# A change to a kernel

A Trainium2 kernel in Tile. Each change is traced through the code before it is run; then its result is given, and at the end why.

## The inputs

From the reference program:

~~~python
kernel_name = 'mk_conv_preact_d4_conv_nchw384_5d5402'
~~~

The reference program's inputs, by name, type and shape:

~~~text
x: float32 [8, 384, 32, 32]
L0_conv_w_qkv: float32 [1152, 384]
L0_conv_w_proj: float32 [384, 384]
L0_conv_b_proj: float32 [384]
L1_conv_offset_w3: float32 [18, 128, 3, 3]
L1_conv_offset_b3: float32 [18]
L1_conv_dw_w3: float32 [128, 3, 3]
L1_conv_pw_w3: float32 [128, 128, 1, 1]
L1_conv_pw_b3: float32 [128]
L1_conv_offset_w5: float32 [50, 128, 5, 5]
L1_conv_offset_b5: float32 [50]
L1_conv_dw_w5: float32 [128, 5, 5]
L1_conv_pw_w5: float32 [128, 128, 1, 1]
L1_conv_pw_b5: float32 [128]
L1_conv_offset_w7: float32 [98, 128, 7, 7]
L1_conv_offset_b7: float32 [98]
L1_conv_dw_w7: float32 [128, 7, 7]
L1_conv_pw_w7: float32 [128, 128, 1, 1]
L1_conv_pw_b7: float32 [128]
L1_conv_fc1_w: float32 [24, 384, 1, 1]
L1_conv_fc2_w: float32 [384, 24, 1, 1]
L2_conv_w_qkv: float32 [384, 1152]
L2_conv_temperature: float32 [1, 8, 1, 1]
L2_conv_w_out: float32 [384, 384]
L2_conv_b_out: float32 [384]
L3_conv_lk_w: float32 [384, 1, 13, 13]
L3_conv_obn: float32 [4, 384]
L3_conv_w5: float32 [384, 1, 5, 5]
L3_conv_w7a: float32 [384, 1, 7, 7]
L3_conv_w7b: float32 [384, 1, 7, 7]
L3_conv_w3a: float32 [384, 1, 3, 3]
L3_conv_w3b: float32 [384, 1, 3, 3]
L3_conv_w3c: float32 [384, 1, 3, 3]
L3_conv_br_bn: float32 [6, 4, 384]
~~~

## The kernel

This version passes the check below. Parts that the changes do not touch are left out, as marked.

~~~python
import heapq
from contextlib import ExitStack
import concourse.bass as bass
import concourse.tile as tile
from concourse import mybir
from concourse._compat import with_exitstack
F32 = mybir.dt.float32
I32 = mybir.dt.int32
AF = mybir.ActivationFunctionType
ALU = mybir.AluOpType
AX = mybir.AxisListType
PSUM = bass.MemoryType.PSUM
DRAM = bass.MemoryType.DRAM
P = 128
B = 8
C = 384
CT = 3
H = W = 32
N = H * W
HALF = 512
# ... lines 21 to 25 left out
PAIRS = HEADS // 2
HP = 2 * HD
KS = (3, 5, 7)
PAD = 3
PW = H + 2 * PAD
TAP0 = (0, 9, 34)
QCH = N // P
class Cells:
    def __init__(self, ks, th, tw, up, down, left, right, groups):
        self.ks, self.th, self.tw = ks, th, tw
        self.up, self.down, self.left, self.right = up, down, left, right
        self.groups = groups
        self.wy, self.wx = th + up + down, tw + left + right
        self.q = self.wy * self.wx
        self.base = H + ks - 1
        self.ny, self.nx = -(-self.base // th), -(-self.base // tw)
        self.quads = -(-self.base // QUAD)
        self.cols = tw * (self.nx - 1) + self.wx
        self.pieces = {3: 4, 5: 2, 7: 1}[ks]
        self.pm = P // self.pieces if self.pieces > 1 else 2 * ks * ks
        self.pn = N // self.pieces
    def kx_range(self, quad):
        return max(0, QUAD * quad - (W - 1)), min(self.ks - 1, QUAD * quad + QUAD - 1)
    def cells_of(self, quad):
        n = QUAD // self.tw
        return range(quad * n, min((quad + 1) * n, self.nx))
    def rows_of(self, k0, k1):
        return k0 // self.th, (H - 1 + k1) // self.th
# ... lines 54 to 60 stand in the diff
WMAX = max(max(c.wy, c.wx) for c in CELLS)
SGAP = 16
PADL = 8
OQUADS = max(c.quads + (c.ks - 1) // QUAD for c in CELLS)
# ... lines 65 to 75 stand in the diff
PITCH = W + RL
BAND = (KL - 1) * PITCH + W
HLEN = 768
HMID = 383
# ... lines 80 to 82 left out
K_ID, K_NQ, K_ONE, K_G1, K_MASK, K_TAP, K_IOTA, K_MID, K_MAX, K_END = 0, 128, 137, 138, 234, 330, 333, 349, 352, 376
@with_exitstack
def kernel_body(ctx: ExitStack, tc: tile.TileContext, t, out):
    nc = tc.nc
    mm = nc.tensor.matmul
    cpool = ctx.enter_context(tc.tile_pool(name="consts", bufs=1))
    small = ctx.enter_context(tc.tile_pool(name="small", bufs=2))
    dpool = ctx.enter_context(tc.tile_pool(name="scratch", bufs=1, space=DRAM))
    cst = cpool.tile([P, K_END], F32, tag="cst", name="cst")
    nc.sync.dma_start(cst, t["cst"])
    g2 = cpool.tile([NG, C], F32, tag="g2", name="g2")
    nc.sync.dma_start(g2, t["g2"])
    ident = cst[:, K_ID : K_ID + P]
# ... lines 96 to 101 stand in the diff
            images[r, i] = dpool.tile([g.cols, g.wy, g.ny, P], F32, tag=f"im{r}{i}", name=f"im{r}{i}")
    def clear(zeros):
        for (r, _), im in images.items():
            g = CELLS[r]
            cols, wy, ny, _ = im.shape
            x0 = g.left + g.ks // 2
            top = g.up + g.ks // 2
            rows = im.rearrange("x w y c -> (x w) (y c)")
# ... lines 110 to 132 left out
        st = small.tile([P, CT, 2, 6], F32, tag="st", name=f"st_{name}")
# ... lines 134 to 139 left out
        at = 8
# ... lines 141 to 162 left out
    def normalize(dst, src, mr, c, rows=slice(None)):
# ... lines 164 to 172 left out
    with tc.tile_pool(name="l3w", bufs=1) as wp:
# ... lines 174 to 188 left out
        rs, _ = scales("bn3")
# ... lines 190 to 210 left out
    def layer0():
        with tc.tile_pool(name="l0w", bufs=1) as wp, tc.tile_pool(name="l0", bufs=1) as sp, tc.tile_pool(
            name="l0s", bufs=6, space=PSUM
        ) as pscore, tc.tile_pool(name="l0a", bufs=1, space=PSUM) as pav:
# ... lines 215 to 222 left out
            bo = wp.tile([P, CT], F32, tag="bo", name="bo0")
            nc.scalar.dma_start(bo, t["bo0"])
            att = sp.tile([P, PAIRS, N], F32, tag="att", name="att")
            nc.vector.memset(att, 0.0)
            va = sp.tile([P, QCH, HEADS, HA], F32, tag="va", name="va")
# ... lines 228 to 233 stand in the diff
                state["x", b] = xb
            halves = [slice(h * HALF, (h + 1) * HALF) for h in range(2)]
# ... lines 236 to 316 left out
            def finish(b):
                xb = state.pop(("x", b))
                for c in range(CT):
                    for h, hs in enumerate(halves):
                        po = pscore.tile([P, HALF], F32, tag="s", name=f"po_{b}_{c}_{h}")
                        for g in range(PAIRS):
                            mm(po, lhsT=wo[:, g, c * P : (c + 1) * P], rhs=att[:, g, hs], start=(g == 0), stop=(g == PAIRS - 1))
                        nc.vector.scalar_tensor_tensor(xb[:, c, hs], po, bo[:, c : c + 1], xb[:, c, hs], ALU.add, ALU.add)
                nc.sync.dma_start(rows_of(x1[b]), xb)
                nc.vector.tensor_copy(mr1[:, b], group_stats(xb, pscore, "s", f"1_{b}", HALF))
# ... lines 327 to 330 left out
            for i in range(len(todo) + 1):
                if i == 1:
                    tc.keep_in_program_order(nc.vector.memset(zeros, 0.0))
                    cleared = clear(zeros)
# ... lines 335 to 340 stand in the diff
                    values(now[0])
                for n in range(QCH):
# ... lines 343 to 363 left out
    def layer1(x2):
        with tc.tile_pool(name="l1w", bufs=1) as wp, tc.tile_pool(name="l1", bufs=2) as sp, tc.tile_pool(
            name="l1v", bufs=1, space=PSUM
        ) as pv, tc.tile_pool(name="l1m", bufs=1, space=PSUM) as pm, tc.manual_schedule():
            pw = wp.tile([P, CT, P], F32, tag="pw", name="pw1")
            nc.scalar.dma_start(pw, t["pw1"])
            pb = wp.tile([P, CT], F32, tag="pb", name="pb1")
            nc.scalar.dma_start(pb, t["pb1"])
            fc1 = wp.tile([P, CT, C // 16], F32, tag="fc1", name="fc1")
            nc.scalar.dma_start(fc1, t["fc1"])
            fc2 = wp.tile([C // 16, C], F32, tag="fc2", name="fc2")
            nc.scalar.dma_start(fc2, t["fc2"])
            dw = wp.tile([P, sum(k * k for k in KS)], F32, tag="dw", name="dw1")
# ... lines 377 to 393 stand in the diff
            ssize = max((k1 + 1 - k0) * g.ks * P for g in CELLS for k0, k1 in g.groups)
            for i in range(3):
                s = wp.tile([P, ssize + 2 * SGAP], F32, tag=f"s{i}", name=f"s{i}")
                nc.gpsimd.memset(s, 0.0)
                weights.append(s)
            for i in range(3):
                v = pv.tile([P, HALF], F32, tag=f"v{i}", name=f"v{i}")
                nc.vector.memset(v, 0.0)
# ... lines 402 to 416 stand in the diff
                i0, i1 = g.rows_of(k0, k1)
                size = (k1 + 1 - k0) * g.ks * (i1 + 1 - i0) * g.th * QUAD * len(quads)
                zsize[i % 2] = max(zsize[i % 2], size)
            zs = [wp.tile([P, n], F32, tag=f"z{i}", name=f"z{i}") for i, n in enumerate(zsize)]
            pieces = [(i, q) for i, task in enumerate(tasks) for q in task[2]]
            def taps_of(p):
                i, q = pieces[p]
                b, r, _, k0, k1 = tasks[i]
                lo, hi = CELLS[r].kx_range(q)
# ... lines 426 to 433 left out
            def ky_of(r, y, k0, k1):
                y0 = y * CELLS[r].th
                return max(k0, y0 - (H - 1)), min(k1, y0 + CELLS[r].th - 1)
            def cost_of(p, bank):
                b, r, q, k0, k1, lo, hi = taps_of(p)
                g = CELLS[r]
                x, y, n = bank
                total = 0.0
                for j in range(n):
# ... lines 443 to 467 stand in the diff
                g = CELLS[r]
                if u == 0:
                    load_image(0)
                    for _ in range(AHEAD):
# ... lines 472 to 497 stand in the diff
                        row = g.up + g.ks // 2 + j
                        places = []
                        for w in range(row % g.th, g.wy, g.th):
                            at = (row - w) // g.th
                            use = [n for n in rows if 0 <= n + at < g.ny]
# ... lines 503 to 506 left out
                        for w, copies, use in places:
                            dst = im[g.left + g.ks // 2, w, use[0] + (row - w) // g.th, :]
                            src = xT[W * j : W * (j + 1), use[0] - n0, :]
                            size = len(use) * P
                            nc.sync.dma_start(
                                bass.AP(
                                    tensor=dst.tensor,
                                    offset=dst.offset,
                                    ap=[[g.wy * g.ny * P, W], [(g.th * g.ny - 1) * P, copies], [1, size]],
# ... lines 516 to 556 stand in the diff
                b, r = units[u]
                g = CELLS[r]
                ks, n2 = g.ks, 2 * g.ks * g.ks
                nc.vector.tensor_reduce(
                    viol[:n2, CT * b + r : CT * b + r + 1],
# ... lines 562 to 565 left out
                )
                yield
# ... lines 568 to 579 stand in the diff
                        off[:n2, :, x0 : x0 + QUAD * n].rearrange("p y (m x) -> p m y x", x=g.tw),
                    )
                    if c == min(QUAD, ks) - 1:
                        owner["off"] = "read"
# ... lines 584 to 598 stand in the diff
                                    continue
                                j = qs[0] - i - ms[0]
                                n = len(qs)
                                src = ps[:, j * n2 : (j + n) * n2].rearrange("p (q y x a) -> p q x y a", q=n, y=ks, x=ks)
                                nc.vector.tensor_tensor(
                                    pt[:, qs[0] : qs[0] + n, :, kx, :].rearrange("p q a y -> p q y a"),
                                    src[:, :, kx],
# ... lines 606 to 614 stand in the diff
                b, r, q, k0, k1, lo, hi = taps_of(p)
                g = CELLS[r]
                nk, nky = hi + 1 - lo, k1 + 1 - k0
                taps = nk * nky
                if step == 0:
                    h = sp.tile([P, HSIZE], F32, tag="h", name=f"h_{p}", bufs=3)
                    assert units.index((b, r)) in placed
                    pt = state["pos", units.index((b, r))]
                    at = 0
                    for a, w in enumerate((g.wy, g.wx)):
                        dst = h[:, at : at + taps * w].rearrange("p (x y w) -> p x y w", x=nk, y=nky)
# ... lines 626 to 642 left out
                        at += taps * w
                    state["h", p] = h
                    return
                h = state["h", p][:, : taps * (g.wy + g.wx)]
                if step == 1:
                    nc.scalar.activation(h, h, AF.Abs)
                else:
                    nc.scalar.activation(h, h, AF.Relu, bias=1.0, scale=-1.0)
            def product(p, x):
                b, r, q, k0, k1, lo, hi = taps_of(p)
                g = CELLS[r]
                nk, nky = hi + 1 - lo, k1 + 1 - k0
                h = state["h", p]
                hy = h[:, x * nky * g.wy :][:, : nky * g.wy].rearrange("p (y w) -> p y w", y=nky)
                hx = h[:, nk * nky * g.wy + x * nky * g.wx :][:, : nky * g.wx].rearrange("p (y w) -> p y w", y=nky)
                st = sp.tile([P, TSIZE], F32, tag="st", name=f"st_{p}_{x}", bufs=3)
                st = st[:, : nky * g.q].rearrange("p (y q) -> p y q", y=nky)
                shape = [P, nky, g.wx, g.wy]
                nc.vector.tensor_tensor(
                    st.rearrange("p y (u w) -> p y u w", u=g.wx),
                    hx.unsqueeze(3).to_broadcast(shape),
                    hy.unsqueeze(2).to_broadcast(shape),
                    ALU.mult,
                )
                state["st", p, x] = st
            def chunks_of(p):
                b, r, q, k0, k1, lo, hi = taps_of(p)
                n = (hi + 1 - lo) * (k1 + 1 - k0)
                m = -(-n // 4)
                ends = [n * (j + 1) // m for j in range(m)]
                return [range(a, z) for a, z in zip([0] + ends, ends)]
            def turned(p, chunk):
                b, r, q, k0, k1, lo, hi = taps_of(p)
                g = CELLS[r]
                nky = k1 + 1 - k0
                ps = pm.tile([P, HALF], F32, tag="t", name=f"pt_{p}_{chunk[0]}", bufs=2)
                for j, k in enumerate(chunk):
                    x, y = divmod(k, nky)
                    nc.tensor.transpose(ps[: g.q, j * P : (j + 1) * P], state["st", p, x][:, y, :], ident)
                assert owner.get(("s", p % 3), p) in (p, "read"), (p, owner)
                owner["s", p % 3] = p
                at = SGAP + chunk[0] * P
                n = len(chunk) * P
                nc.scalar.activation(weights[p % 3][: g.q, at : at + n], ps[: g.q, :n], AF.Identity)
            def load_patches(c):
# ... lines 688 to 691 left out
                row = g.ny * P
# ... lines 693 to 766 left out
                acc = sp.tile([P, H, W], F32, tag="acc", name=f"acc_{b}_{r}")
                nc.gpsimd.memset(acc, 0.0)
                state["acc", b, r] = acc
            def end(b, r):
# ... lines 771 to 781 left out
                if r == 0:
                    state["se", b] = small.tile([P, CT, 2], F32, tag="se", name=f"se_{b}")
                se = state["se", b]
# ... lines 785 to 794 stand in the diff
                if not ending or r == 0:
                    nc.sync.dma_start(state["od", b][r * P : (r + 1) * P, :], acc)
                yield 1
                nc.vector.tensor_tensor(se[:, r, 0:1], half[:, 0:1], half[:, 1:2], ALU.add)
                nc.vector.tensor_reduce(se[:, r, 1:2], acc, AX.X, ALU.max)
                if r < CT - 1:
                    return
# ... lines 802 to 826 stand in the diff
                        nc.vector.scalar_tensor_tensor(late[c], o, gate[:, c : c + 1], late[c], ALU.mult, ALU.add)
                        nc.sync.dma_start(x2[b, c * P : (c + 1) * P, :], late[c])
                    return
                for c in range(CT):
                    for h in range(2):
                        hs = slice(h * HALF, (h + 1) * HALF)
                        yield 1
                        xs = sp.tile([P, HALF], F32, tag="xr", name=f"xr1_{b}_{c}_{h}", bufs=1)
                        nc.sync.dma_start(xs, x1[b, c * P : (c + 1) * P, hs])
                        o = sp.tile([P, HALF], F32, tag="or", name=f"or_{b}_{c}_{h}", bufs=1)
                        nc.sync.dma_start(o, state["od", b][c * P : (c + 1) * P, hs])
# ... lines 838 to 843 stand in the diff
            iota = cst[:, K_IOTA : K_IOTA + WMAX]
            events, tails = [], []
            def at(time, run):
                events.append((time, len(events), run))
            banks = [banks_of(p) for p in range(len(pieces))]
            costs = [[cost_of(p, bank) for bank in banks[p]] for p in range(len(pieces))]
# ... lines 850 to 860 left out
            for p in range(len(pieces)):
                b, r, q, k0, k1, lo, hi = taps_of(p)
                n = starts[p]
                for j, bank in enumerate(banks[p]):
                    key = b, r, bank[0]
# ... lines 866 to 870 left out
                    n += costs[p][j] * sizes[p] / sum(costs[p])
            for c, key in enumerate(columns):
                time = first_use[key] - XLEAD
                if c >= XBUFS:
                    time = max(time, last_use[columns[c - XBUFS]] + 0.001)
                assert time < first_use[key]
                at(time, lambda c=c: load_patches(c))
            firsts = {}
            for p in range(len(pieces)):
                b, r, q, k0, k1, lo, hi = taps_of(p)
                chunks = chunks_of(p)
                before = starts[p - 1] if p else starts[p] - 10.0
                least = starts[p - 2] if p > 1 else -1e9
                span = starts[p] - before
                made, nky = 0, k1 + 1 - k0
                for j, chunk in enumerate(chunks):
                    time = max(before - MARGIN + span * j / len(chunks), least + 0.001 * (j + 1))
                    if j == 0:
                        firsts[p] = time
                        for step, lead in enumerate(HLEADS):
                            at(time - lead, lambda p=p, step=step: hats(p, step))
                    while made <= chunk[-1] // nky:
                        at(time - PLEAD, lambda p=p, x=made: product(p, x))
                        made += 1
                    at(time, lambda p=p, chunk=chunk: turned(p, chunk))
            for i in range(len(tasks)):
                b, r, quads, k0, k1 = tasks[i]
                made = accumulations(i)
                t1 = ends[i + 1] if i + 1 < len(tasks) else 2 * ends[i] - begins[i]
# ... lines 900 to 908 left out
            for p, (i, q) in enumerate(pieces):
                first_of.setdefault(tasks[i][:2], p)
            due = [min(firsts[first_of[u]] - HLEADS[0] - 17.0, starts[first_of[u]]) for u in units]
            work = []
# ... lines 913 to 919 stand in the diff
            points, at_u = [(due[0] - work[0], 0.0), (due[0], total[1])], 0
            while at_u < len(units) - 1:
                x0, y0 = points[-1]
                best = max(range(at_u + 1, len(units)), key=lambda u: ((total[u + 1] - y0) / (due[u] - x0), u))
# ... lines 924 to 933 left out
            def add(time, run):
                nonlocal count
                count += 1
                heapq.heappush(heap, (time, count, run))
# ... lines 938 to 964 left out
    def layer1_any(x2):
        with tc.tile_pool(name="l1x", bufs=1) as xpool, tc.tile_pool(name="l1w", bufs=1) as wp, tc.tile_pool(name="l1", bufs=2) as sp, tc.tile_pool(
            name="l1d", bufs=2, space=DRAM
        ) as dp, tc.tile_pool(name="l1acc", bufs=2, space=PSUM) as pacc, tc.tile_pool(
# ... lines 969 to 975 left out
            grid = wp.tile([2 * KS[-1] ** 2, N], F32, tag="grid", name="grid")
# ... lines 977 to 979 left out
            pb = wp.tile([P, CT], F32, tag="pb", name="pb1")
# ... lines 981 to 983 left out
            fc2 = wp.tile([C // 16, C], F32, tag="fc2", name="fc2")
# ... lines 985 to 992 left out
            xp = wp.tile([P, PW, PW], F32, tag="xp", name="xp")
# ... lines 994 to 1008 left out
                xT = sp.tile([P, QCH, P], F32, tag="xT", name=f"xT_{b}_{r}")
# ... lines 1010 to 1039 left out
                    state["acc", b, r] = pacc.tile([P, N], F32, tag="acc", name=f"acc_{b}_{r}")
# ... lines 1041 to 1066 left out
                nc.vector.tensor_copy(acc, state["acc", b, r])
# ... lines 1068 to 1083 left out
                hid = small.tile([nh, 2], F32, tag="hid", name=f"hid_{b}")
# ... lines 1085 to 1094 left out
                gate = small.tile([P, CT], F32, tag="gate", name=f"gate_{b}")
# ... lines 1096 to 1111 left out
    def layers23(x2, x3):
# ... lines 1113 to 1130 left out
        with tc.tile_pool(name="l3x", bufs=1) as xpool:
# ... lines 1132 to 1134 left out
    def layer2(x2, x3, take, spread):
        with tc.tile_pool(name="l2w", bufs=1) as wp, tc.tile_pool(name="l2", bufs=2) as sp, tc.tile_pool(
            name="l2a", bufs=7, space=PSUM
        ) as pa, tc.tile_pool(
# ... lines 1139 to 1148 left out
            tmp = wp.tile([HP, PAIRS], F32, tag="tmp", name="temp2")
# ... lines 1150 to 1158 left out
            def at(time, run):
                count[0] += 1
                heapq.heappush(heap, (time, count[0], run))
# ... lines 1162 to 1177 left out
                st = small.tile([P, CT, 2, 6], F32, tag="st", name=f"st_{name}")
# ... lines 1179 to 1232 left out
                xT = sp.tile([P, QCH, C], F32, tag="xT", name=f"xT2_{b}", bufs=1)
# ... lines 1234 to 1273 left out
            def product(b, i):
                gr = state["gr", b]
                if i == 0:
                    state["tq", b] = sp.tile([P, CT, C], F32, tag="tq", name=f"tq_{b}", bufs=1)
                    state["wt", b] = sp.tile([P, CT, 2, C], F32, tag="wt", name=f"wt_{b}", bufs=1)
                for r in range(CT):
                    ps = pa.tile([P, HALF], F32, tag="a", name=f"pq2_{b}_{i}_{r}")
                    for c in range(CT):
                        mm(
                            ps[:, :C],
                            lhsT=gr[:, c, r * P : (r + 1) * P],
                            rhs=wqk[:, c, i * C : (i + 1) * C],
                            start=(c == 0),
                            stop=(c == CT - 1),
                        )
                    if i == 0:
                        nc.scalar.activation(state["tq", b][:, r], ps[:, :C], AF.Identity)
                    nc.vector.tensor_tensor(state["wt", b][:, r, i], ps[:, :C], wqk[:, r, i * C : (i + 1) * C], ALU.mult)
                    yield CT * C / 600
# ... lines 1293 to 1326 left out
                nc.vector.tensor_scalar(rn, state["pn", b][:HP, lo:hi], NORM_EPS * NORM_EPS, None, ALU.max)
# ... lines 1328 to 1333 left out
                a = sp.tile([HP, PAIRS, HP], F32, tag="at", name=f"at_{b}")
# ... lines 1335 to 1429 left out
                xT = sp.tile([P, Q4, H, B], F32, tag="xT", name=f"xT3_{c}")
                for b in range(B):
                    xs = sp.tile([P, N], F32, tag="xs", name=f"xs3_{c}_{b}", bufs=3)
# ... lines 1433 to 1490 left out
        pf = pp.tile([P, P], F32, tag="pf", name="pflag")
# ... lines 1492 to 1503 left out
    cst = np.zeros((P, K_END), np.float32)
# ... lines 1505 to 1508 left out
    cst[[0, 64], K_ONE] = 1.0
# ... lines 1510 to 1515 left out
    for r, ks in enumerate(KS):
# ... lines 1517 to 1521 left out
        half = np.where(np.arange(2 * c.ks**2) % 2 == 0, (c.up + c.down) / 2, (c.left + c.right) / 2)
# ... lines 1523 to 1529 left out
    grid = np.zeros((2 * KS[-1] ** 2, N), np.float32)
# ... lines 1531 to 1555 left out
    for r, ks in enumerate(KS):
# ... lines 1557 to 1602 left out
~~~

## The check

Each version is built for the chip and then run in the instruction-level simulator with its race detector on. The run must end, and the outputs must be finite and agree with the reference within bounds. A version can fail by a data race, a semaphore race, a deadlock, NaN or inf, wrong values, a read of memory that it has not written, or a refusal by the build. The simulator fills memory that was never written with NaN and refuses most reads of bytes that still belong to an earlier tile. Tile gives a tile its slot at its first write; tiles of one tag take their slots in the order in which the code first writes them, while other ready work may be reordered; a deadlock over slots is found when the kernel is built.

## Change 1, to the kernel above

~~~diff
--- before.py
+++ after.py
@@ -54,7 +54,7 @@
 QUAD = 4
 CELLS = (
     Cells(3, 4, 4, 3, 3, 3, 4, ((0, 2),)),
-    Cells(5, 4, 4, 3, 3, 3, 4, ((0, 4),)),
+    Cells(5, 4, 4, 3, 3, 3, 4, ((0, 2), (3, 4))),
     Cells(7, 3, 2, 5, 4, 4, 4, ((0, 3), (4, 6))),
 )
 STRIP = 2
@@ -65,11 +65,32 @@
 OPITCH = 48
 WCH = 4
 AHEAD = 2
+PLANE = (0, 20, 38, 57)
+PSIDE = (17, 16, 16)
+PLACE = ((1, 2), (0, 1))
+def phase(ks, kind, i):
+    f = (7 - ks) // 2
+    js = ((2 * i,), (2 * i + 1,), (2 * i, 2 * i + 1))[kind]
+    return [j - f for j in js if 0 <= j - f < ks]
+def jobs_of(ks):
+    taps = [[i for i in range(4) if phase(ks, kind, i)] for kind in range(3)]
+    made = []
+    for tx in range(3):
+        for group in {3: ((0, 1, 2),), 5: ((1, 2), (0,)), 7: ((0,), (1,), (2,))}[ks]:
+            lists = [[(iy, ix) for iy in taps[ty] for ix in taps[tx]] for ty in group]
+            steps = []
+            for k in range(max(map(len, lists))):
+                steps += [(j, ty, *lists[j][k], k == 0, k == len(lists[j]) - 1) for j, ty in enumerate(group) if k < len(lists[j])]
+            made.append((tx, group, steps))
+    return made
+JOBS = [jobs_of(ks) for ks in KS]
+SLOTS = [sum(len(steps) for _, _, steps in jobs) for jobs in JOBS]
 HLEADS = (7.0, 4.5, 3.0)
 PLEAD = 2.0
 MARGIN = 2.5
 XLEAD = 14.0
 XBUFS = 4
+WFEW = 11
 NORM_EPS = 1e-12
 KL = 13
 RL = KL // 2
@@ -96,6 +117,9 @@
     g1 = cst[:, K_G1 : K_G1 + CT * NG].rearrange("p (c g) -> p c g", c=CT)
     x1 = dpool.tile([B, C, N], F32, tag="x1", name="x1")
     mr1 = cpool.tile([P, B, CT, 2], F32, tag="mr1", name="mr1")
+    phases = [
+        dpool.tile([P, SLOTS[r], g.pm], F32, tag=f"phases{r}", name=f"phases{r}") for r, g in enumerate(CELLS)
+    ]
     images = {}
     for r, g in enumerate(CELLS):
         for i in range(2):
@@ -228,6 +252,26 @@
             nc.vector.memset(va[:, :, :, 0:1], 1.0)
             zeros = sp.tile([P, max(g.ny * P for g in CELLS)], F32, tag="zeros", name="zeros")
             state = {}
+            def sums(r):
+                g = CELLS[r]
+                ow = sp.tile([P, g.ks, g.ks, g.pm], F32, tag="ow", name=f"ow_{r}")
+                tc.keep_in_program_order(nc.vector.memset(ow[:, 0, 0, 0:1], 0.0))
+                nc.gpsimd.dma_start(ow, t[f"ow{r}"])
+                slots = [(ty, tx, iy, ix) for tx, _, steps in JOBS[r] for _, ty, iy, ix, _, _ in steps]
+                for at in range(0, len(slots), WFEW):
+                    some = slots[at : at + WFEW]
+                    made = sp.tile([P, WFEW, CELLS[-1].pm], F32, tag="wf", name=f"wf_{r}_{at}", bufs=2)
+                    made = made.rearrange("p k o -> p (k o)")[:, : len(some) * g.pm].rearrange("p (k o) -> p k o", k=len(some))
+                    for k, (ty, tx, iy, ix) in enumerate(some):
+                        terms = [ow[:, y, x, :] for y in phase(g.ks, ty, iy) for x in phase(g.ks, tx, ix)]
+                        dst = made[:, k, :]
+                        if len(terms) == 1:
+                            nc.gpsimd.tensor_copy(dst, terms[0])
+                        else:
+                            nc.gpsimd.tensor_tensor(dst, terms[0], terms[1], ALU.add)
+                        for term in terms[2:]:
+                            nc.gpsimd.tensor_tensor(dst, dst, term, ALU.add)
+                    nc.gpsimd.dma_start(phases[r][:, at : at + len(some)], made)
             def load(b):
                 xb = sp.tile([P, CT, N], F32, tag="xb", name=f"x0_{b}", bufs=3)
                 nc.sync.dma_start(xb, rows_of(t["x"][b]))
@@ -335,6 +379,8 @@
                 elif i > 1:
                     tc.keep_in_program_order(nc.vector.memset(zeros[:, 0:1], 0.0))
                     next(cleared, None)
+                if i in (3, 5, 7):
+                    sums((i - 3) // 2)
                 ahead = todo[i] if i < len(todo) else None
                 now = todo[i - 1] if i else None
                 if now and now[1] == 0:
@@ -377,17 +423,19 @@
             nc.scalar.dma_start(dw, t["dw1c"])
             om, place = [], []
             for r, g in enumerate(CELLS):
-                o = wp.tile([g.pieces * g.pm, 1], F32, tag=f"om{r}", name=f"om{r}")
-                nc.scalar.dma_start(o, t[f"om{r}"])
-                nc.vector.tensor_tensor(o, o, cst[: g.pieces * g.pm, K_MID + r : K_MID + r + 1], ALU.add)
+                o = wp.tile([g.pieces * g.pm, 3], F32, tag=f"om{r}", name=f"om{r}")
+                nc.scalar.dma_start(o[:, 0:1], t[f"om{r}"])
+                nc.vector.tensor_tensor(o[:, 0:1], o[:, 0:1], cst[: g.pieces * g.pm, K_MID + r : K_MID + r + 1], ALU.add)
+                nc.vector.tensor_tensor(o[:, 1:2], o[:, 0:1], o[:, 0:1], ALU.add)
+                nc.vector.tensor_tensor(o[:, 2:3], o[:, 1:2], o[:, 1:2], ALU.add)
                 om.append(o)
                 pl = wp.tile([P, g.ks, 2], F32, tag=f"pl{r}", name=f"pl{r}")
                 nc.scalar.dma_start(pl, t[f"place{r}"])
                 place.append(pl)
             nc.vector.memset(viol, 0.0)
-            xp = wp.tile([P, PW, PW], F32, tag="xp", name="xp")
-            nc.vector.memset(xp, 0.0)
-            inner = xp[:, PAD : PAD + H, PAD : PAD + W]
+            side = PLANE[-1]
+            planes = wp.tile([P, side, side], F32, tag="xp", name="xp")
+            nc.vector.memset(planes, 0.0)
             off = wp.tile([P, H, OPITCH], F32, tag="off", name="off")
             nc.vector.memset(off, 0.0)
             weights, sums = [], []
@@ -402,15 +450,33 @@
                 sums.append(v)
             owner = {}
             placed = set()
+            held = []
+            def spare(name, *steps):
+                while len(held) > 1:
+                    finish(held[0])
+                made = pm.tile([P, HALF], F32, tag="m", name=name, bufs=2)
+                held.append([(lambda step=step: step(made)) for step in steps])
+                return made, held[-1]
+            def advance(item):
+                if item:
+                    item.pop(0)()
+                if not item and any(item is x for x in held):
+                    held[:] = [x for x in held if x is not item]
+            def finish(item):
+                while any(item is x for x in held):
+                    advance(item)
             state = {}
             turn = [0]
             units = [(b, r) for b in range(B) for r in range(CT)]
             tasks = []
             for b, r in units:
                 g = CELLS[r]
-                for q0 in range(0, g.quads, STRIP):
+                edges = list(range(0, g.quads, STRIP))
+                if len(g.groups) == 1 and len(edges) % 2:
+                    edges.pop()
+                for q0, q1 in zip(edges, edges[1:] + [g.quads]):
                     for k0, k1 in g.groups:
-                        tasks.append((b, r, tuple(range(q0, min(q0 + STRIP, g.quads))), k0, k1))
+                        tasks.append((b, r, tuple(range(q0, q1)), k0, k1))
             zsize = [0, 0]
             for i, (b, r, quads, k0, k1) in enumerate(tasks):
                 g = CELLS[r]
@@ -443,25 +509,23 @@
                     a, z = ky_of(r, y + j, k0, k1)
                     total += max(4 * (hi + 1 - lo) * (z + 1 - a) * g.th * g.tw / 2.4, 214) + 6
                 return total / 1e3
+            def tap_cost(r, n):
+                return 4 * 270 / 2400 / n
             def load_image(u):
                 b, r = units[u]
-                state["xs", u] = sp.tile([P, N], F32, tag="tmp", name=f"xs1_{u}")
+                state["xs", u] = sp.tile([P, N], F32, tag="tmp", name=f"xs1_{u}", bufs=1)
                 nc.sync.dma_start(state["xs", u], x1[b, r * P : (r + 1) * P, :])
-            def weights_of(u):
-                g = CELLS[units[u][1]]
-                nh = max(1, g.pn // HALF)
-                return [(h, ky, kx) for h in range(nh) for ky in range(g.ks) for kx in range(0, g.ks, WCH)]
-            chunks_w = [(u, *w) for u in range(len(units)) for w in weights_of(u)]
+            chunks_w = [(u, w) for u in range(len(units)) for w in range(0, SLOTS[units[u][1]], WCH)]
             loaded = {}
             def load_weights():
                 if len(loaded) < len(chunks_w):
-                    u, h, ky, kx = key = chunks_w[len(loaded)]
-                    b, r = units[u]
+                    u, w = key = chunks_w[len(loaded)]
+                    r = units[u][1]
                     g = CELLS[r]
-                    m = min(WCH, g.ks - kx)
-                    cw = sp.tile([P, WCH * CELLS[-1].pm], F32, tag="cw", name=f"cw_{u}_{h}_{ky}_{kx}", bufs=AHEAD + 1)
+                    m = min(WCH, SLOTS[r] - w)
+                    cw = sp.tile([P, WCH * CELLS[-1].pm], F32, tag="cw", name=f"cw_{u}_{w}", bufs=AHEAD + 1)
                     cw = cw[:, : m * g.pm].rearrange("p (k o) -> p k o", k=m)
-                    nc.sync.dma_start(cw, t[f"ow{r}"][:, ky, kx : kx + m])
+                    nc.sync.dma_start(cw, phases[r][:, w : w + m])
                     loaded[key] = cw
             def image(u):
                 b, r = units[u]
@@ -472,26 +536,36 @@
                         load_weights()
                 xs = state.pop(("xs", u))
                 normalize(xs, xs, mr1[:, b], r)
-                if u + 1 < len(units):
-                    load_image(u + 1)
                 yield 1.0
-                nc.scalar.activation(inner, xs.rearrange("p (h w) -> p h w", h=H), AF.Identity)
+                grid = xs.rearrange("p (h w) -> p h w", h=H)
+                for ty, (py, sy) in enumerate(PLACE):
+                    rows = planes[:, PLANE[ty] + sy : PLANE[ty] + sy + 16]
+                    for tx, (px, sx) in enumerate(PLACE):
+                        nc.scalar.activation(rows[:, :, PLANE[tx] + sx : PLANE[tx] + sx + 16], grid[:, py::2, px::2], AF.Identity)
+                    at = PLANE[2] + 1
+                    nc.gpsimd.tensor_tensor(rows[:, :, at : at + 16], grid[:, py::2, 0::2], grid[:, py::2, 1::2], ALU.add)
+                    yield 0.3
+                row = [planes[:, PLANE[ty] + sy : PLANE[ty] + sy + 16] for ty, sy in ((0, 2), (1, 1), (2, 1))]
+                nc.gpsimd.tensor_tensor(row[2], row[0], row[1], ALU.add)
                 yield 0.3
                 im = images[r, b % 2]
                 px = g.th * W
                 for n0 in range(0, -(-N // px), 4):
                     chunks = range(n0, min(n0 + 4, -(-N // px)))
-                    pt = pm.tile([P, HALF], F32, tag="m", name=f"pt_{u}_{n0}", bufs=2).rearrange("p (n c) -> p n c", c=P)
+                    xT = sp.tile([P, 4, P], F32, tag="xT", name=f"xT_{u}_{n0}", bufs=1)
+                    full = [n for n in chunks if (n + 1) * px <= N]
+                    def evacuate(pt, xT=xT, chunks=chunks, full=full):
+                        pt = pt.rearrange("p (n c) -> p n c", c=P)
+                        for m, k in ((px, len(full)), (N % px, len(chunks) - len(full))):
+                            if m and k:
+                                at = 0 if m == px else len(full)
+                                nc.scalar.activation(xT[:m, at : at + k, :], pt[:m, at : at + k, :], AF.Identity)
+                    pt, item = spare(f"pt_{u}_{n0}", evacuate)
                     for n in chunks:
                         m = min(px, N - n * px)
-                        nc.tensor.transpose(pt[:m, n - n0, :], xs[:, n * px : n * px + m], ident)
+                        nc.tensor.transpose(pt[:m, (n - n0) * P : (n - n0 + 1) * P], xs[:, n * px : n * px + m], ident)
                     yield 0.5
-                    xT = sp.tile([P, 4, P], F32, tag="xT", name=f"xT_{u}_{n0}")
-                    full = [n for n in chunks if (n + 1) * px <= N]
-                    for m, k in ((px, len(full)), (N % px, len(chunks) - len(full))):
-                        if m and k:
-                            at = 0 if m == px else len(full)
-                            nc.scalar.activation(xT[:m, at : at + k, :], pt[:m, at : at + k, :], AF.Identity)
+                    finish(item)
                     yield 0.5
                     for j in range(g.th):
                         rows = [n for n in chunks if g.th * n + j < H]
@@ -516,41 +590,77 @@
                                 ),
                                 bass.AP(tensor=src.tensor, offset=src.offset, ap=[src.ap[0], [0, copies], [1, size]]),
                             )
-                    yield 0.5
+                    yield 2.0
+                if u + 1 < len(units):
+                    load_image(u + 1)
             def offsets(u):
                 b, r = units[u]
                 g = CELLS[r]
-                ks, n2 = g.ks, 2 * g.ks * g.ks
-                n = min(g.pn, HALF)
-                rows = H // g.pieces
-                for h in range(max(1, g.pn // HALF)):
-                    po = pm.tile([P, HALF], F32, tag="c", name=f"po1_{u}_{h}")
-                    for ky in range(ks):
-                        for kx in range(ks):
-                            k = kx % WCH
-                            if k == 0:
-                                load_weights()
-                                cw = loaded[u, h, ky, kx]
-                            y, x = PAD - ks // 2 + ky, PAD - ks // 2 + kx
-                            for i in range(g.pieces):
-                                y0 = y + i * rows + h * n // W
-                                mm(
-                                    po[i * g.pm : (i + 1) * g.pm, :n],
-                                    lhsT=cw[:, k, :],
-                                    rhs=xp[:, y0 : y0 + n // W, x : x + W],
-                                    start=(ky == 0 and kx == 0),
-                                    stop=(ky == ks - 1 and kx == ks - 1),
-                                )
-                            yield 4 * n / 2400
-                    assert owner.get("off", u) in (u, "read")
-                    owner["off"] = u
-                    for i in range(g.pieces):
-                        y0 = i * rows + h * n // W
+                n2 = 2 * g.ks * g.ks
+                few = {3: 100, 5: 4, 7: 2}[g.ks]
+                assert u == 0 or u - 1 in placed
+                half = sp.tile([P, OSIZE], F32, tag="oc", name=f"eo_{u}")
+                half = half[:n2, : 2 * H * 17].rearrange("p (t y x) -> p t y x", t=2, x=17)
+                slot = 0
+                for tx, group, steps in JOBS[r]:
+                    cols = PSIDE[tx]
+                    if group[0] == JOBS[r][0][1][0]:
+                        three = sp.tile([P, 3, 17, 17], F32, tag="pr", name=f"pr_{u}_{tx}", bufs=1)[:n2]
+                    po = pm.tile([P, HALF], F32, tag="c", name=f"po1_{u}_{tx}_{group[0]}")
+                    cost, made = 0.0, 0
+                    for j, ty, iy, ix, start, stop in steps:
+                        k = slot % WCH
+                        if k == 0:
+                            load_weights()
+                        cw = loaded[u, slot - k]
+                        rows = PSIDE[ty]
+                        y, x = PLANE[ty] + iy, PLANE[tx] + ix
+                        mm(
+                            po[j * g.pm : (j + 1) * g.pm, : rows * cols],
+                            lhsT=cw[:, k, :],
+                            rhs=planes[:, y : y + rows, x : x + cols],
+                            start=start,
+                            stop=stop,
+                        )
+                        slot += 1
+                        cost += tap_cost(r, len(group))
+                        made += 1
+                        if made == few * len(group):
+                            yield cost
+                            cost, made = 0.0, 0
+                    if made:
+                        yield cost
+                    for j, ty in enumerate(group):
+                        rows = PSIDE[ty]
+                        weight = (1, 0, 2)[ty] * (1, 0, 2)[tx]
+                        bias = {}
+                        if weight:
+                            k = (1, 2, 4).index(weight)
+                            bias = {"bias": om[r][j * g.pm : j * g.pm + n2, k : k + 1]}
                         nc.scalar.activation(
-                            off[:n2, y0 : y0 + n // W, PADL : PADL + W],
-                            po[i * g.pm : i * g.pm + n2, :n].rearrange("p (y x) -> p y x", x=W),
+                            three[:, ty, :rows, :cols],
+                            po[j * g.pm : j * g.pm + n2, : rows * cols].rearrange("p (y x) -> p y x", x=cols),
                             AF.Identity,
-                            bias=om[r][i * g.pm : i * g.pm + n2],
+                            **bias,
+                        )
+                    yield 0.3
+                    if group[-1] != JOBS[r][-1][1][-1]:
+                        continue
+                    a, b_, c_ = (three[:, ty, :16, :cols] for ty in range(3))
+                    sub = half[:, tx % 2, :, :cols]
+                    nc.gpsimd.tensor_tensor(sub[:, 0::2], a, b_, ALU.add)
+                    nc.gpsimd.tensor_tensor(c_, c_, b_, ALU.subtract)
+                    nc.gpsimd.tensor_tensor(sub[:, 1::2], c_, three[:, 0, 1:17, :cols], ALU.subtract)
+                    if tx == 1:
+                        assert owner.get("off", u) in (u, "read")
+                        owner["off"] = u
+                        nc.gpsimd.tensor_tensor(
+                            off[:n2, :, PADL : PADL + W : 2], half[:, 0, :, :16], half[:, 1, :, :16], ALU.add
+                        )
+                        nc.gpsimd.tensor_tensor(half[:, 1, :, :16], half[:, 1, :, :16], half[:, 0, :, 1:17], ALU.add)
+                    if tx == 2:
+                        nc.gpsimd.tensor_tensor(
+                            off[:n2, :, PADL + 1 : PADL + W : 2], half[:, 0, :, :16], half[:, 1, :, :16], ALU.subtract
                         )
                     yield 0.3
             def positions(u):
@@ -568,12 +678,12 @@
                 pt = sp.tile([P, g.quads, 2, ks, ks], F32, tag=f"pos{r}", name=f"pos_{u}", bufs=1)
                 state["pos", u] = pt
                 few = HALF // n2
-                later = []
+                last = []
                 for c in range(min(QUAD, ks)):
                     kxs = range(c, ks, QUAD)
                     lo = 1 - len(kxs)
                     n = g.quads - lo
-                    oc = sp.tile([P, OQUADS * P], F32, tag="oc", name=f"oc_{u}_{c}")
+                    oc = sp.tile([P, OSIZE], F32, tag="oc", name=f"oc_{u}_{c}")
                     x0 = PADL + QUAD * lo - c
                     nc.gpsimd.tensor_copy(
                         oc[:n2, : n * P].rearrange("p (m y x) -> p m y x", y=H, x=g.tw),
@@ -584,15 +694,7 @@
                     yield 1.5
                     for m0 in range(lo, g.quads, few):
                         ms = range(m0, min(m0 + few, g.quads))
-                        ps = pm.tile([P, HALF], F32, tag="m", name=f"ps_{u}_{c}_{m0}", bufs=2)
-                        for j, m in enumerate(ms):
-                            nc.tensor.transpose(
-                                ps[:, j * n2 : (j + 1) * n2], oc[:n2, (m - lo) * P : (m + 1 - lo) * P], ident[:n2, :n2]
-                            )
-                        yield
-                        while later:
-                            later.pop(0)()
-                        def add(ps=ps, ms=ms, kxs=kxs):
+                        def add(ps, ms=ms, kxs=kxs):
                             for i, kx in enumerate(kxs):
                                 qs = [m + i for m in ms if 0 <= m + i < g.quads]
                                 if not qs:
@@ -606,9 +708,17 @@
                                     place[r].unsqueeze(1).to_broadcast([P, n, ks, 2]),
                                     ALU.add,
                                 )
-                        later.append(add)
-                while later:
-                    later.pop(0)()
+                        ps, item = spare(f"ps_{u}_{c}_{m0}", add)
+                        for j, m in enumerate(ms):
+                            nc.tensor.transpose(
+                                ps[:, j * n2 : (j + 1) * n2], oc[:n2, (m - lo) * P : (m + 1 - lo) * P], ident[:n2, :n2]
+                            )
+                        last.append(item)
+                        yield
+                        while len(last) > 1:
+                            finish(last.pop(0))
+                for item in last:
+                    finish(item)
                 placed.add(u)
                 yield
             def hats(p, step):
@@ -785,10 +895,12 @@
                 half = small.tile([P, 2], F32, tag="half", name=f"half_{b}_{r}")
                 for h in range(2):
                     hs = slice(h * HALF, (h + 1) * HALF)
-                    po = pm.tile([P, HALF], F32, tag="m", name=f"pp_{b}_{r}_{h}", bufs=2)
+                    def point(po, h=h, hs=hs):
+                        nc.scalar.activation(acc[:, hs], po, AF.Identity, bias=pb[:, r : r + 1], accum_out=half[:, h : h + 1])
+                    po, item = spare(f"pp_{b}_{r}_{h}", point)
                     mm(po, lhsT=pw[:, r, :], rhs=acc[:, hs], start=True, stop=True)
                     yield 1
-                    nc.scalar.activation(acc[:, hs], po, AF.Identity, bias=pb[:, r : r + 1], accum_out=half[:, h : h + 1])
+                    finish(item)
                     yield 1
                 if r == 0:
                     state["od", b] = dpool.tile([C, N], F32, tag="od", name=f"od_{b}", bufs=2)
@@ -802,25 +914,29 @@
                 nc.vector.tensor_scalar(se[:, :, 0], se[:, :, 0], 1.0 / N, None, ALU.mult)
                 yield 1
                 nh = C // 16
-                pf = pm.tile([P, HALF], F32, tag="m", name=f"pf_{b}", bufs=2)
+                hid = small.tile([nh, 2], F32, tag="hid", name=f"hid_{b}")
+                gate = small.tile([P, CT], F32, tag="gate", name=f"gate_{b}")
+                def hidden(pf):
+                    nc.vector.tensor_scalar(hid, pf[:nh, 0:2], 0.0, None, ALU.max)
+                def outer(pf):
+                    for c in range(CT):
+                        for i in range(2):
+                            mm(
+                                pf[:, 8 + c : 9 + c],
+                                lhsT=fc2[:, c * P : (c + 1) * P],
+                                rhs=hid[:, i : i + 1],
+                                start=(i == 0),
+                                stop=(i == 1),
+                            )
+                def gates(pf):
+                    nc.scalar.activation(gate, pf[:, 8 : 8 + CT], AF.Sigmoid)
+                pf, item = spare(f"pf_{b}", hidden, outer, gates)
                 for c in range(CT):
                     mm(pf[:nh, 0:2], lhsT=fc1[:, c, :], rhs=se[:, c, :], start=(c == 0), stop=(c == CT - 1))
-                yield 1
-                hid = small.tile([nh, 2], F32, tag="hid", name=f"hid_{b}")
-                nc.vector.tensor_scalar(hid, pf[:nh, 0:2], 0.0, None, ALU.max)
-                yield 1
-                for c in range(CT):
-                    for i in range(2):
-                        mm(
-                            pf[:, 8 + c : 9 + c],
-                            lhsT=fc2[:, c * P : (c + 1) * P],
-                            rhs=hid[:, i : i + 1],
-                            start=(i == 0),
-                            stop=(i == 1),
-                        )
-                yield 1
-                gate = small.tile([P, CT], F32, tag="gate", name=f"gate_{b}")
-                nc.scalar.activation(gate, pf[:, 8 : 8 + CT], AF.Sigmoid)
+                for _ in range(3):
+                    yield 1
+                    advance(item)
+                finish(item)
                 if ending:
                     for c in range(CT):
                         o = state["map", c] if c else late[CT]
@@ -838,6 +954,7 @@
                         yield 6
                         nc.vector.scalar_tensor_tensor(xs, o, gate[:, c : c + 1], xs, ALU.mult, ALU.add)
                         nc.sync.dma_start(x2[b, c * P : (c + 1) * P, hs], xs)
+            OSIZE = max(OQUADS * P, 2 * H * 17)
             HSIZE = max((k1 + 1 - k0) * g.ks * (g.wy + g.wx) for g in CELLS for k0, k1 in g.groups)
             TSIZE = max((k1 + 1 - k0) * g.q for g in CELLS for k0, k1 in g.groups)
             XROW = max(g.ny for g in CELLS) * P
@@ -913,7 +1030,7 @@
             for b, r in units:
                 g = CELLS[r]
                 n = -(-N // (g.th * W))
-                work.append(2.0 + 1.5 * -(-n // 4) + sum(4 * min(g.pn, HALF) / 2400 * g.ks**2 + 0.3 for _ in range(max(1, g.pn // HALF))))
+                work.append(2.9 + 3.0 * -(-n // 4) + sum(len(steps) * tap_cost(r, len(group)) + 0.3 for _, group, steps in JOBS[r]) + 0.9)
             total = [0.0]
             for w in work:
                 total.append(total[-1] + w)
~~~

### Trace

1. The diff, in order.
- `CELLS`: the 5×5 branch gets groups `((0, 2), (3, 4))`.
- New constants `PLANE`, `PSIDE`, `PLACE`, `JOBS`, `SLOTS`, `WFEW`.
- New DRAM tiles `phases{r}`, shape `[P, SLOTS, pm]`.
- Layer 0 gains `sums(r)` at `i in (3, 5, 7)`, with tags `ow` and `wf`.
- Layer 1: `om` gets 3 columns; `xp` becomes a 57×57 `planes`.
- `spare/advance/finish` wrap PSUM tag `m`.
- Task strips may merge.
- `load_image` moves, `tmp` and `xT` get `bufs=1`, and `cw` reads `phases`.
- `image`, `offsets`, `positions`, `end` are rewritten around these; `OSIZE` sizes `oc`.

2. Does the split into jobs compute the same convolution? The old read began at `PAD - ks // 2 + ky`, so out(y) = Σ_j w_j xp[y+j], with j = ky+f and f = (7-ks)//2, the `f` of `phase`. Let E[m]=xp[2m], O[m]=xp[2m+1], with H0 the even-j and H1 the odd-j weights.
- Even output: H0E[m]+H1O[m] = a+b.
- Odd output: H0O[m]+H1E[m+1]. The code forms c − b − `three[:, 0, 1:17]`, which is right if plane 2 holds Z[m]=O[m]+E[m+1].

3. What do the planes hold? Input row 2k+1 is xp[2k+4]=E[k+2], and row 2k is O[k+1]. `PLACE = ((1, 2), (0, 1))` says exactly that. Z[k+1]=x[2k]+x[2k+1]; the columns start at `PLANE[2] + 1` and add `0::2` and `1::2`. The rows are `row[2] = row[0] + row[1]` from starts 2, 21 and 39, over all 57 columns. All match.

4. Can a matmul read outside a plane? Kind 0: 17 rows and i up to 3 give index 19, size 20. Kind 1: 16 rows and i up to 2 for 7×7 give 17, size 18. Kind 2: 15+3=18, size 19. The halos are zero from `nc.vector.memset(planes, 0.0)`, and only interiors are rewritten, apart from the halo columns of `row[2]`, which get zero plus zero. In bounds and written.

5. Slot numbers and the weights in DRAM. Taps per kind are 2,1,2 for 3×3; 2,3,3 for 5×5; 4,3,4 for 7×7. `SLOTS` = 25, 64, 121. `sums` writes 11 at a time: 25 is 11+11+3; 64 ends with at=55 and 9; 121 is eleven full trips. `sums` and `offsets` both enumerate `steps` under `JOBS[r]`, so slot numbers agree. Each weight is the sum of 1, 2 or 4 terms: copy, first add, then `terms[2:]`. The sliced `made` is `[P, len(some), pm]`, matching the destination. Every slot of `phases` is written before layer 1, and Tile carries that DRAM dependency.

6. `cw` prefetch. Keys are (u, w), w in steps of 4. `load_weights()` runs when `slot % 4 == 0`: 7, 16 and 31 times, the same as the chunk counts. Two are loaded ahead into three slots, so chunk n+2 takes the slot of n−1, whose matmuls are already issued. For slot 120 the chunk has m=1 and k=0. Agrees.

7. Do accumulation groups in `po` clear one another? The Trainium skill's page on PSUM states that `first_mm` clears the 2 KiB bank on the quadrants written, and groups in different quadrants are independent. For 3×3, starts are 0, 32, 64 with M=32; for 5×5, 0 and 64 with M=64; for 7×7 one M=98 at a time. The quadrants are disjoint. Output is at most 17·17=289 columns, below 512.

8. Bias weights. Even sums take a+b → 1+0; odd take c−b−a → 2−0−1=1; products are 1, 2, 4 in both axes. `om` columns hold b, 2b, 4b, and the two new adds fill columns 1 and 2 from column 0. The largest bias slice is 64+50=114 for 5×5, within 128 rows. Correct.

9. Column recombination through `half`. tx=0 stores A in half[0] with 17 columns; tx=1 stores B in half[1]; even columns = A+B; then half[1] = B + A[1:17]. tx=2 overwrites half[0] with C, and odd columns = C − half[1]. `off` columns 8,10,… and 9,11,… receive 16 each. The 5×5 order (1,2),(0) allocates `three` on group[0]=1 and recombines after (0,); 3×3 and 7×7 recombine at kind 2. Each read of `three` is inside written rows and columns.

10. Engine legality. The added GpSimd compute instructions touch `planes`, `xs`, `three`, `half`, `off` in layer 1 and `ow` and `made` in `sums`, all SBUF. PSUM `po` is read only by ScalarE. The skill's PSUM page bars GpSimd there, and no new operand breaks this.

11. Can `spare` run an evacuation before its matmuls exist? `held.append` happens inside `spare`, but each caller issues transposes or matmuls with no `yield` between, so another generator cannot intervene. At a third request `finish(held[0])` emits the oldest reader first, so at most one older tile is unfinished when a new one is written, and two slots suffice. If the newer one finishes first, the new tile takes a free slot. A second `finish` or `advance` on an emptied item does nothing. For `pf`, `hidden`, `outer`, `gates` stay in list order even when forced.

12. Late-bound names. `evacuate` uses `px`, which the `PLACE` loop also assigns, but `px = g.th * W` precedes every call. `xT`, `chunks`, `full`, `ms`, `kxs`, `hs` are bound as defaults. Closes.

13. Single slots. `xs` of unit u+1 is loaded after the last transpose of u is issued, and `image(u+1)` pops it later. `xT` is rewritten only after the earlier chunk's image DMAs are issued. Tile supplies the waits; no cycle appears.

14. `eo_{u}` shares tag `oc` with `positions`. It lives from tx=0 to the end of `offsets(u)`. `assert u == 0 or u - 1 in placed` demands that the previous positions be finished; the driver that orders these is left out, so it cannot be checked here. `OSIZE` = max(1408, 1088) = 1408, unchanged.

15. Groups and strips. 5×5 rows for (3,4): i0=0, i1=8; y=0 gives ky 3..3, y=8 gives 3..4, never empty. 3×3 strips become (0,2),(2,4),(4,6),(6,9); tasks per image 4+10+10=24. `zsize` = [8064, 6048] against [8064, 7200] before: 4608 bytes saved. The other changes are planes +7220, `pr` +3468, `tmp` −4096, `xT` −2048, `st` −840. The net is about −900 bytes. Layer 0 grows by 19208+8624 bytes; its total cannot be formed.

16. Forecast. No printed line yields a fault. The riskiest new access is the shared PSUM tag `m`, closed by `while len(held) > 1: finish(held[0])`. What remains open is the hidden driver behind the `placed` assertion and layer 0's space. A pass is expected.

Verdict before the run: it passes the check (chance of passing: 77 in 100).

### Result

The version deadlocked.

~~~text
DeadlockException: Deadlock detected!
Tile h_26_12890 (needed by I-12891, InstTensorTensor from kernel.py::747) is waiting for a slot of tag 'h' of pool 'l1' (bufs=3); all of that tag's slots are held by h_23_12639, h_24_12750, h_25_12820.
Tile st_23_4_12810 (needed by I-12811, InstTensorTensor from kernel.py::771) is waiting for a slot of tag 'st' of pool 'l1' (bufs=3); all of that tag's slots are held by st_23_1_12748, st_23_2_12787, st_23_3_12808.
Tile ps_2_2_4_12813 (needed by I-12814, InstMatmult from kernel.py::713) is waiting for a slot of tag 'm' of pool 'l1m' (bufs=2); all of that tag's slots are held by ps_2_1_9_12771, ps_2_2_-1_12802.
If the tiles on a line above must be live at the same time, raise bufs= for their tag or give some of them another tag.
  line 1716, in kernel: with _tile.TileContext(nc) as tc:
~~~

## Trying a fix

The `CELLS` split makes pieces with `nky` = 2. Piece 23 is quad 6, rows 3 to 4: ten taps, chunks ending at 3, 6 and 10. Products 3 and 4 come `PLEAD` before chunk 2, hence likely before `turned` of chunk 1, the last reader of `st_23_1`. VectorE's `st_23_4` product then waits for that transpose. Instruction numbers place the add freeing `ps_2_1_9` behind this product, while TensorE's `ps_2_2_4` waits for the add, ahead of the transpose: a cycle. `h_26` waits behind it, as `h_23` serves the same product. Each product must follow the transposes that free its `st` slot. A fourth buffer costs 1920 bytes and leaves the lead unbounded; bounding times costs none. `h` has the same unguarded lead, so it is bounded too.

~~~diff
--- before.py
+++ after.py
@@ -994,4 +994,5 @@
                 at(time, lambda c=c: load_patches(c))
             firsts = {}
+            st_free, h_free = [-1e9] * 3, [-1e9] * 3
             for p in range(len(pieces)):
                 b, r, q, k0, k1, lo, hi = taps_of(p)
@@ -1001,4 +1002,5 @@
                 span = starts[p] - before
                 made, nky = 0, k1 + 1 - k0
+                st_base = len(st_free)
                 for j, chunk in enumerate(chunks):
                     time = max(before - MARGIN + span * j / len(chunks), least + 0.001 * (j + 1))
@@ -1006,9 +1008,14 @@
                         firsts[p] = time
                         for step, lead in enumerate(HLEADS):
-                            at(time - lead, lambda p=p, step=step: hats(p, step))
+                            at(max(time - lead, h_free[-3]), lambda p=p, step=step: hats(p, step))
                     while made <= chunk[-1] // nky:
-                        at(time - PLEAD, lambda p=p, x=made: product(p, x))
+                        st_time = max(time - PLEAD, st_free[-3], h_free[-3])
+                        at(st_time, lambda p=p, x=made: product(p, x))
+                        st_free.append(time)
                         made += 1
                     at(time, lambda p=p, chunk=chunk: turned(p, chunk))
+                    for x in range(chunk[0] // nky, made):
+                        st_free[st_base + x] = time
+                h_free.append(st_time)
             for i in range(len(tasks)):
                 b, r, quads, k0, k1 = tasks[i]
~~~

A product now follows the last `turned` on the `st` tile three before it, and `hats` follows the last product three pieces earlier, so both slot waits point backward. With `nky` at least 2, no chunk of four taps spans four products. Equal times rest on the event index, if the left-out driver sorts by it. No bytes are added. Left are the unseen driver, another early order in the shorter pieces, and the space totals that the deadlock may have hidden. Chance of passing: 70 in 100.

The patched version passed the check.

The message settles the "likely" of the try: `st_23_1` still holds its slot while `st_23_4` waits, so the turn of chunk 1 had not been issued ahead of the blocked `ps_2_2_4`. The pass shows that the two bounds together remove the deadlock, and the bound on product times by earlier turns is the one that breaks the reported cycle; the change is kept, and the patched version was not run on a chip. It cures the fault and gives up part of the `PLEAD` lead where the bound binds. The pass was with both bounds in place, so the need of the `h_free` bound is not proven. That equal times keep their index order is a guess at the left-out driver. The try's "Each product must follow the transposes that free its `st` slot" is stricter than the rule: a product issued earlier only waits, and it deadlocks only where those transposes are themselves held up by it.

## Why change 1 failed

The rule that decides the case comes from the code and the message: a slot's freeing reader must not be queued behind an instruction that itself waits, directly or through another engine, for that slot. Tile inserts the waits, but `tc.manual_schedule()` and the event times fix the order here.

Before the change, a 5×5 column held five taps and a chunk at most four, so a chunk asked for at most one new `st` tile. With 25 taps in seven chunks over a longer span, that likely kept the lead within three tiles.

On a chip. The build stops while the instructions are being ordered, so no program exists and nothing reaches a chip.

The trace in hindsight. Step 11 found "two slots suffice" for tag `m` because `spare` emits the oldest reader first. It did not ask what stands before that reader on VectorE: a `product` that may itself wait on TensorE. Step 16 closes tag `m` on the same omission, and its "No printed line yields a fault" is false. The patched version keeps two slots for tag `m` and three for `st`, so neither count was the fault; step 13 speaks of `xs` and `xT`, which are not in the cycle.

Step 15 used the new 5×5 groups for rows, tasks and bytes, but no step ran `chunks_of` against the `product` loop for `nky` 2. A full piece of ten taps adds columns 0 and 1, then 2, then 3 and 4, so the fifth tile needs a slot that only the second turn frees. Comparing `span * j / len(chunks)` with `PLEAD` would then have raised the question.

To carry over. When a change alters how many tiles a step asks for, or when, under a manually timed issue order, list each tile's last reader. Where every tile's last reader is issued before the write that needs its slot, all the slot waits point backward and close no cycle; one such reader alone is not safe, as the add freeing `ps_2_1_9` shows. Where a reader is issued later, check that nothing ahead of it on its own queue waits, directly or through another engine, for that write.
